# Per-tile layer norm before the expert matmuls moved from the Vector engine to the Scalar engine, with the mean column stored as a shift

A Trainium2 kernel in raw Bass, reviewed for correctness before it was run.

## The reference

~~~python
import numpy as np
import jax
import jax.numpy as jnp
def _softmax(x, axis=-1):
    return jax.nn.softmax(x, axis=axis)
def _gelu(x):
    return jax.nn.gelu(x, approximate=True)
def _silu(x):
    return jax.nn.silu(x)
def _sigmoid(x):
    return jax.nn.sigmoid(x)
def _layernorm(x, axis=-1, eps=1e-05):
    m = jnp.mean(x, axis=axis, keepdims=True)
    v = jnp.var(x, axis=axis, keepdims=True)
    return (x - m) / jnp.sqrt(v + eps)
def _scatter_add(tgt, idx, src, axis=0):
    return tgt.at[idx].add(src)
def _segment_sum(src, seg, n):
    return jax.ops.segment_sum(src, seg, n)
kernel_name = 'mk_flamingo_gated_d1_seqx_r8_c08eb0'
def setup_inputs(seed: int=0):
    np.random.seed(seed)
    _w = jnp.asarray
    def _rec_inputs():
        import jax
        import jax.numpy as jnp
        _rk = jax.random.key(seed)
        x = -0.0003929 + 0.9999 * jax.random.normal(jax.random.fold_in(_rk, 1), (64, 64, 128), jnp.float32)
        _lenS = 64 - jax.random.randint(jax.random.fold_in(_rk, 7), (64,), 0, max(1, 64 // 4) + 1, jnp.int32)
        _lenS2 = 64 - jax.random.randint(jax.random.fold_in(_rk, 8), (64,), 0, max(1, 64 // 4) + 1, jnp.int32)
        _ctx_512P = jax.random.normal(jax.random.fold_in(_rk, 11), (64, 16, 64), jnp.float32)
        _ctx_512c = jax.random.dirichlet(jax.random.fold_in(_rk, 511), 0.3 * jnp.ones((16,), jnp.float32), (64, 64))
        _ctx_512t = jnp.einsum('bsk,bkd->bsd', _ctx_512c, _ctx_512P)
        _ctx_512t = _ctx_512t * jax.lax.rsqrt(jnp.mean(jnp.square(_ctx_512t)) + 1e-12) * 0.953939
        ctx_512 = 4.13588e-05 + 0.999923 * (_ctx_512t + 0.3 * jax.random.normal(jax.random.fold_in(_rk, 611), (64, 64, 64), jnp.float32))
        _g = jax.random.normal(jax.random.fold_in(_rk, 9001), (2, 1), jnp.float32)
        _g = jnp.sign(_g) * jnp.maximum(jnp.abs(_g), 1.0) + (_g == 0) * 1.0
        g_xattn = _g[0]
        g_ffn = _g[1]
        return (x, ctx_512, g_xattn, g_ffn)
    x, ctx_512, g_xattn, g_ffn = _rec_inputs()
    def _L0_xattn_setup():
        import jax, jax.numpy as jnp
        import numpy as np
        B, LQ, LK = (8, 256, 256)
        QD, KD, VD = (128, 64, 64)
        key = jax.random.key(seed)
        ks = jax.random.split(key, 9)
        s = 0.02
        return {'query': jax.random.normal(ks[0], (B, LQ, QD), jnp.float32), 'key': jax.random.normal(ks[1], (B, LK, KD), jnp.float32), 'value': jax.random.normal(ks[2], (B, LK, VD), jnp.float32), 'Wq': jax.random.normal(ks[3], (QD, QD), jnp.float32) * s, 'bq': jnp.zeros((QD,), jnp.float32), 'Wk': jax.random.normal(ks[4], (KD, QD), jnp.float32) * s, 'bk': jnp.zeros((QD,), jnp.float32), 'Wv': jax.random.normal(ks[5], (VD, QD), jnp.float32) * s, 'bv': jnp.zeros((QD,), jnp.float32)}
    _L0_xattn_all = _L0_xattn_setup()
    _L0_xattn_in = {k: v for k, v in _L0_xattn_all.items() if k in ('Wq', 'bq', 'Wk', 'bk', 'Wv', 'bv')}
    del _L0_xattn_all
    def _L0_ffn_setup():
        import jax, jax.numpy as jnp
        import numpy as np
        B, S, H, FFN, E = (2, 256, 128, 512, 8)
        key = jax.random.key(seed)
        k0, k1, k2, k3 = jax.random.split(key, 4)
        return {'hidden_states': jax.random.normal(k0, (B, S, H), dtype=jnp.float32), 'Wr': jax.random.normal(k1, (H, E), dtype=jnp.float32) * 0.02, 'br': jnp.zeros((E,), dtype=jnp.float32), 'W1': jax.random.normal(k2, (E, H, FFN), dtype=jnp.float32) * 0.02, 'W2': jax.random.normal(k3, (E, FFN, H), dtype=jnp.float32) * 0.02}
    _L0_ffn_all = _L0_ffn_setup()
    _L0_ffn_in = {k: v for k, v in _L0_ffn_all.items() if k in ('Wr', 'br', 'W1', 'W2')}
    del _L0_ffn_all
    return {'x': x, 'ctx_512': ctx_512, 'g_xattn': g_xattn, 'g_ffn': g_ffn, 'L0_xattn_Wq': _L0_xattn_in['Wq'], 'L0_xattn_bq': _L0_xattn_in['bq'], 'L0_xattn_Wk': _L0_xattn_in['Wk'], 'L0_xattn_bk': _L0_xattn_in['bk'], 'L0_xattn_Wv': _L0_xattn_in['Wv'], 'L0_xattn_bv': _L0_xattn_in['bv'], 'L0_ffn_Wr': _L0_ffn_in['Wr'], 'L0_ffn_br': _L0_ffn_in['br'], 'L0_ffn_W1': _L0_ffn_in['W1'], 'L0_ffn_W2': _L0_ffn_in['W2']}
def reference(x, ctx_512, g_xattn, g_ffn, L0_xattn_Wq, L0_xattn_bq, L0_xattn_Wk, L0_xattn_bk, L0_xattn_Wv, L0_xattn_bv, L0_ffn_Wr, L0_ffn_br, L0_ffn_W1, L0_ffn_W2):
    import jax
    import jax.numpy as jnp
    def _L0_xattn_ref(query, key, value, Wq, bq, Wk, bk, Wv, bv):
        import jax, jax.numpy as jnp
        import numpy as np
        B, LQ, LK = (8, 256, 256)
        QD, KD, VD = (128, 64, 64)
        q = jnp.einsum('bld,de->ble', query, Wq) + bq
        k = jnp.einsum('bld,de->ble', key, Wk) + bk
        v = jnp.einsum('bld,de->ble', value, Wv) + bv
        scores = jnp.einsum('bqe,bke->bqk', q, k)
        attn = jax.nn.softmax(scores, axis=-1)
        out = jnp.einsum('bqk,bke->bqe', attn, v)
        return out
    def _L0_ffn_ref(hidden_states, Wr, br, W1, W2):
        import jax, jax.numpy as jnp
        import numpy as np
        B, S, H, FFN, E = (2, 256, 128, 512, 8)
        b, s, h = hidden_states.shape
        x = hidden_states.reshape(-1, h)
        route = jax.nn.sigmoid(x @ Wr + br)
        max_prob = jnp.max(route, axis=1, keepdims=True)
        max_ind = jnp.argmax(route, axis=1)
        out = jnp.zeros_like(x)
        n_experts = Wr.shape[1]
        for e in range(n_experts):
            mask = (max_ind == e)[:, None].astype(x.dtype)
            y = jax.nn.gelu(x @ W1[e], approximate=False) @ W2[e]
            out = out + mask * y
        out = out * max_prob
        return out.reshape(b, s, h)
    x = x + jnp.tanh(g_xattn[0]) * _L0_xattn_ref(_layernorm(x, axis=-1), ctx_512, ctx_512, L0_xattn_Wq, L0_xattn_bq, L0_xattn_Wk, L0_xattn_bk, L0_xattn_Wv, L0_xattn_bv)
    x = x + jnp.tanh(g_ffn[0]) * _L0_ffn_ref(_layernorm(x, axis=-1), L0_ffn_Wr, L0_ffn_br, L0_ffn_W1, L0_ffn_W2)
    return x
_drawn_inputs = setup_inputs
def setup_inputs(seed=0):
    import zlib
    import numpy as np
    out = dict(_drawn_inputs(seed))
    spreads = {'L0_xattn_bq': (0.0, 0.8),
     'L0_xattn_bk': (0.0, 0.8),
     'L0_xattn_bv': (0.0, 0.1),
     'L0_ffn_br': (0.0, 0.284)}
    factors = {'L0_xattn_Wq': 5.022, 'L0_xattn_Wk': 4.58}
    for name, (base, spread) in spreads.items():
        noise = np.random.default_rng([zlib.crc32(name.encode()), seed]).standard_normal(out[name].shape)
        drawn = base * np.exp(spread * noise) if base else spread * noise
        out[name] = jnp.asarray(drawn.astype(out[name].dtype))
    for name, factor in factors.items():
        out[name] = (out[name] * factor).astype(out[name].dtype)
    return out
~~~

## The kernel before

This version passed the check below.

Parts that the change does not touch are left out, as marked.

~~~python
from contextlib import ExitStack
import concourse.bass as bass
from concourse import mybir
P = 128
F32 = mybir.dt.float32
BF16 = mybir.dt.bfloat16
I32 = mybir.dt.int32
ALU = mybir.AluOpType
ACT = mybir.ActivationFunctionType
AX = mybir.AxisListType
LN_EPS = 1e-5
GT = 4
RING = 6
DEEP = 4
NORMED = 4
ROUTED = 8
VALUES = ROUTED
MEAN, RSTD, SCALE, TOKEN, ROW = 128, 129, 130, 131, 132
def after(eng, s, g, each=1):
    if g >= 0:
        eng.wait_ge(s, (g + 1) * each)
def attention_moe(nc, x, ctx_in, g_xattn, g_ffn, Wq, bq, Wk, bk, Wv, bv, Wr, br, W1, W2, out):
    B, S, D = x.shape
    KD = ctx_in.shape[2]
    KA = KD + 1
    E, _, F = W1.shape
    WR_AT = 96
    WR_END = WR_AT + E
    QR = P
    XW = E + D
    VW = XW + 1
    N = B * S
    TILES = N // P
    NG = TILES // GT
    FC = F // P
    FFN_TILES = (N + E * (P - 1)) // P
    REGION = N + P
    STAGES = [(NG - 5, 5), (NG - 3, 13), (NG - 1, 21), (NG, FFN_TILES)]
    STAGE_TILES = [(0 if s == 0 else STAGES[s - 1][1], t) for s, (_, t) in enumerate(STAGES)]
    STAGE_OF_GROUP = [min(s for s, (groups, _) in enumerate(STAGES) if g < groups) for g in range(NG)]
    STAGE_AT = {groups: s for s, (groups, _) in enumerate(STAGES)}
    BATCHES = [(0, 0, 5), (1, 5, 4), (1, 9, 4), (2, 13, 4), (2, 17, 4), (3, 21, 6), (3, 27, 6), (3, 33, 6)]
    BATCH_AT = {first: i for i, (_, first, _) in enumerate(BATCHES)}
    BATCH_MIDDLE = {first + n // 2: i for i, (_, first, n) in enumerate(BATCHES)}
    LAST_STAGE = len(STAGES) - 1
    RSTD2_AT = {0: 1, 3: 2, 6: 3, 9: 4, 12: 5, 15: 6, 19: 7}
    RSTD1_AT, NORM_AT = 2, {4: 0, 5: 1}
    PAUSED = FFN_TILES - 8
    MOST = max(t1 - t0 for t0, t1 in STAGE_TILES)
    assert all(groups * GT * P - E * (P - 1) > (t - 1) * P for groups, t in STAGES[:-1])
    assert sum(n for _, _, n in BATCHES) == FFN_TILES and max(n for _, _, n in BATCHES) <= RING
    assert D == P and S == 64 and KD == 64 and GT * P == 512 and NG == 8 and F == 512
    assert (E - 1) * REGION // P + 1 < 256
    assert ROW == D + 4 and E == ROUTED and KA <= WR_AT and P - WR_AT == 32
    scratch = nc.dram_tensor("scratch", (E * REGION, ROW), F32, kind="Internal").ap()
    x_tok = x.rearrange("b s d -> (b s) d").rearrange("(t p) d -> p t d", p=P)
    ctx_tok = ctx_in.rearrange("b s d -> (b s) d").rearrange("(t p) d -> p t d", p=P)
    out_tok = out.rearrange("b s d -> (b s) d")
    with ExitStack() as stack:
        def sb(name, shape, dt=F32):
            return stack.enter_context(nc.sbuf_tensor(name, shape, dt))
        def sem(name):
            return stack.enter_context(nc.semaphore(name))
        def bank(name, n=1):
            return stack.enter_context(nc.psum_tensor(name, [P, n, 512], F32))
# ... lines 66 to 91 left out
        mv1 = sb("mv1", [P, TILES, 4])
        rows = sb("rows", [P, TILES, E + ROW])
        row_at = sb("row_at", [P, TILES], I32)
        ctx_sb = [sb(f"ctx_{g}", [P, GT, KA]) for g in range(NG)]
        stats1 = sb("stats1", [P, TILES, 6])
        stats2 = sb("stats2", [P, GT, 6])
        xn = [sb(f"xn_{i}", [P, GT, D]) for i in range(NORMED)]
        xnT = [sb(f"xnT_{i}", [P, GT * P]) for i in range(2)]
# ... lines 100 to 119 left out
        no_shift = sb("no_shift", [P, 1])
        pad_rows = sb("pad_rows", [P, ROW])
        tile_no = sb("tile_no", [1, MOST, E])
        tile_row = sb("tile_row", [1, MOST])
        ones_e = sb("ones_e", [1, E])
        weights_at = sb("weights_at", [1, FFN_TILES], I32)
        tile_at = sb("tile_at", [1, FFN_TILES], I32)
        counts = [sb(f"counts_{s}", [1, E]) for s in range(len(STAGES))]
        count_up = [sb(f"count_up_{s}", [1, E], I32) for s in range(len(STAGES))]
# ... lines 129 to 152 left out
        token_at = sb("token_at", [P, MOST], I32)
        tok = [sb(f"tok_{j}", [P, ROW]) for j in range(FFN_TILES)]
        tokn = [sb(f"tokn_{i}", [P, D]) for i in range(2)]
        toknT = [sb(f"toknT_{i}", [P, P]) for i in range(DEEP)]
        w1_now = [sb(f"w1_now_{i}", [P, F]) for i in range(DEEP)]
# ... lines 158 to 208 left out
        ROUTING = 5
# ... lines 210 to 214 left out
        starts_ready, repeats_ready, repeats_done, skip_ready = (
            sem("starts_ready"), sem("repeats_ready"), sem("repeats_done"), sem("skip_ready"))
        tok_in = [sem(f"tok_in{j}") for j in range(FFN_TILES)]
        tok_out = sem("tok_out")
        tokn_ready, toknT_copied, y_added = sem("tokn_ready"), sem("toknT_copied"), sem("y_added")
        toknT_done, h_done, y_done = sem("toknT_done"), sem("h_done"), sem("y_done")
        gelu_done, w1_copied = sem("gelu_done"), sem("w1_copied")
        def live(g):
            return 0 <= g < NG
        def x_of(g, t):
            return x_all[:, g * GT + t, E:XW]
        def group(g):
            return slice(g * GT, (g + 1) * GT)
        def column(g, c):
            return rows[:, group(g), E + c:E + c + 1]
        def prefix_ps(g):
            return pf_ps[0 if g < NG - 3 else 1]
        def norm_split(g):
            return (2, 2) if g < 2 else (0, GT) if g < 4 else (0, 2)
        def normed(g, engine):
            return sum((a, b - a, GT - b)[engine] for a, b in map(norm_split, range(g)))
        def lead(j):
            return 3 if j < 7 else 2
        block = stack.enter_context(nc.Block(no_gpsimd_drain=True))
        @block.sync
        def _(sp):
# ... lines 241 to 255 left out
            sp.dma_start(scratch.rearrange("(e r) c -> r e c", r=REGION)[0:P, :, :],
                         pad_rows[:].unsqueeze(1).broadcast_to([P, E, ROW])).then_inc(guards_written, 16)
            at_regs = [sp.alloc_register(f"tile{m}") for m in range(RING)]
            def read_places(first, n):
                sp.reg_load(at_regs[0:n], tile_at[0:1, first:first + n])
            def load_tiles(first, n):
                for u, r in enumerate(at_regs[0:n]):
                    at = sp.snap(r, min_val=0, max_val=E * REGION - P)
                    sp.dma_start(tok[first + u][:], scratch[bass.ds(at, P), :]).then_inc(tok_in[first + u], 16)
            for s in range(len(STAGES)):
                sp.wait_ge(table_ready, s + 1)
                for stage, first, n in BATCHES:
                    if stage == s:
# ... lines 269 to 273 left out
                        load_tiles(first, n)
            sp.wait_ge(tok_out, 16 * FFN_TILES)
        @block.gpsimd
        def _(pool):
# ... lines 278 to 310 left out
            def normalise_one(g, t):
# ... lines 312 to 314 left out
                nc.gpsimd.tensor_scalar(xn[g % NORMED][:, t, :], x_of(g, t), no_shift[:], mv1[:, at, 2:3],
                                        ALU.add, ALU.mult).then_inc(xn_ready_pool, 1)
            def normalise(g):
                for t in range(*norm_split(g)):
                    normalise_one(g, t)
            rstd1(0)
            nc.gpsimd.iota(rows[:, :, E + TOKEN:E + ROW].bitcast(I32), [[P, TILES]], base=0, channel_multiplier=1
                           ).then_inc(ids_ready, 1)
            nc.gpsimd.memset(pad_rows[:, 0:TOKEN], 0.0)
            nc.gpsimd.iota(pad_rows[:, TOKEN:ROW].bitcast(I32), [[0, 1]], base=N,
                           channel_multiplier=0).then_inc(pads_ready, 1)
            nc.gpsimd.iota(tile_no[:], [[1, MOST], [0, E]], base=0, channel_multiplier=0,
# ... lines 327 to 346 left out
            def rstd2(g):
                pool.wait_ge(ln2_stats, g + 1)
                nc.gpsimd.tensor_tensor(column(g, RSTD), column(g, RSTD), minus_half[:].unsqueeze(2), ALU.pow
                                        ).then_inc(rstd2_ready, 1)
            def scatter_rows(g, t):
                nc.gpsimd.indirect_dma_start(
                    out=scratch, out_offset=bass.IndirectOffsetOnAxis(ap=row_at[:, g * GT + t:g * GT + t + 1], axis=0),
                    in_=rows[:, g * GT + t, E:E + ROW], in_offset=None
                    ).then_inc(scattered[STAGE_OF_GROUP[g]], 16)
            rstd2(0)
# ... lines 357 to 365 left out
            def scatter_tile(j):
                pool.wait_ge(y_added, j + 1)
                t0 = STAGE_TILES[LAST_STAGE][0]
                at = tok[j][:, TOKEN:ROW].bitcast(I32) if j < t0 else token_at[:, j - t0:j - t0 + 1]
                nc.gpsimd.indirect_dma_start(
                    out=out_tok, out_offset=bass.IndirectOffsetOnAxis(ap=at, axis=0),
                    in_=tok[j][:, 0:D], in_offset=None, bounds_check=N - 1, oob_is_err=False).then_inc(tok_out, 16)
            pool.wait_ge(ids_ready, 1)
            for at in range(NG * GT):
# ... lines 375 to 385 left out
                else:
                    pause()
            for j in range(FFN_TILES):
                scatter_tile(j)
                if j < PAUSED:
                    pause()
        @block.scalar
        def _(act):
# ... lines 394 to 415 left out
            def normalise(g):
                act.wait_ge(rstd1_ready, g + 1)
                after(act, xnT_done, g - NORMED)
                for t in range(norm_split(g)[1], GT):
                    at = g * GT + t
                    nc.scalar.activation(xn[g % NORMED][:, t, :], x_of(g, t), ACT.Identity, scale=mv1[:, at, 2:3]
                                         ).then_inc(xn_ready_act, 1)
            def copy_xnT(g):
# ... lines 424 to 427 left out
                act.wait_ge(ctxT_done, g + 1)
                after(act, scores_done, g - 3)
                after(act, v_done, g - 3)
                nc.scalar.copy(ctxT[g % 3][:].rearrange("c p b t k -> c p t b k"),
                               bank_x[0:KA, :].rearrange("c (p t b k) -> c p t b k", p=GT // 2, t=2, b=2)
                               ).then_inc(ctxT_copied, 1)
            def copy_qT(g):
                act.wait_ge(qT_done, g + 1)
                after(act, scores_done, g - 2)
                after(act, routeT_done, g - 2)
                nc.scalar.activation(qT[g % 2][:], bank_q[0:QR, :], ACT.Identity, bias=bqk_sb[:, 0:1]
                                     ).then_inc(qT_copied, 1)
            def copy_v(g):
                act.wait_ge(v_done, g + 1)
                after(act, attn_done, g - 2)
                nc.scalar.copy(values[g % 2][:].rearrange("p (b t) c -> p b t c", b=2), v_ps).then_inc(v_copied, 1)
            def copy_probsT(g):
                act.wait_ge(probsT_done, g + 1)
                after(act, attn_done, g - 2)
                nc.scalar.copy(probsT[g % 2][:], pT_ps).then_inc(probsT_copied, 1)
            def exp_scores(g):
                after(act, probsT_done, g - 2)
                act.wait_ge(max_done, g + 1)
                for t in range(GT):
                    last = nc.scalar.activation(probs[g % 2][:, t, :], s_ps[:, t, :], ACT.Exp,
                                                bias=minus_max[g % 2][:, t:t + 1])
                last.then_inc(probs_ready, 1)
            def tanh_logits(g):
                act.wait_ge(logits_ready, g + 1)
                after(act, onehot_ready, g - 2)
                nc.scalar.activation(tanh_half[g % 2][:], logits[g % 2][:], ACT.Tanh, scale=0.5).then_inc(tanh_ready, 1)
            def gelu(j):
                act.wait_ge(h_done, j + 1)
                after(act, y_done, j - DEEP)
                nc.scalar.activation(hT[j % DEEP][:], h_ps[j % DEEP], ACT.Gelu).then_inc(gelu_done, 1)
            copy_ctxT(0)
            normalise(0)
            copy_xnT(0)
            act.wait_ge(gates_spread, 1)
            nc.scalar.activation(tanh_gates[:], gates_ps, ACT.Tanh).then_inc(gates_ready, 1)
            act.wait_ge(folded_copied, 2)
            copy_qT(0)
            copy_ctxT(1)
            normalise(1)
            for k in range(NG):
                exp_scores(k)
                if k == 0:
                    copy_xnT(1)
                    copy_v(0)
                    copy_ctxT(2)
                else:
                    if live(k + 2):
                        copy_ctxT(k + 2)
                    if k == 3:
                        tanh_logits(1)
                    copy_v(k)
                copy_probsT(k)
                if live(k + 1):
                    copy_qT(k + 1)
                if live(k + 2):
                    copy_xnT(k + 2)
                if k == 1:
                    tanh_logits(0)
                if live(k + 3):
                    normalise(k + 3)
                if k > 3:
                    tanh_logits(k - 2)
                if k == NG - 2:
                    act.wait_ge(expert_w_in, 16 * 2)
                    copy_w1(0)
                    copy_w1(1)
            nc.scalar.activation(gelu_table[:], tanh_gates[:], ACT.Gelu)
            copy_w1(2)
            copy_w1(3)
            for j in range(FFN_TILES):
                gelu(j)
                if j == 1:
                    tanh_logits(NG - 2)
                if j == 3:
                    tanh_logits(NG - 1)
                if j + DEEP < FFN_TILES:
                    copy_w1(j + DEEP)
        @block.vector
        def _(dve):
            def layer_stats1(g, then_variance=True):
                dve.wait_ge(x_in[g], 16)
                for t in range(g * GT, (g + 1) * GT):
                    last = nc.vector.bn_stats(stats1[:, t, :], x_all[:, t, E:XW])
                last.then_inc(bn1, 1)
                dve.wait_ge(bn1, g + 1)
                for t in range(g * GT, (g + 1) * GT):
                    last = nc.vector.bn_aggr(mv1[:, t, 0:2], stats1[:, t, :])
                last.then_inc(aggregated1, 1)
                if then_variance:
                    variance1(g)
            def variance1(g):
                dve.wait_ge(aggregated1, g + 1)
                var = mv1[:, group(g), 1:2]
                nc.vector.tensor_scalar(var, var, LN_EPS, None, ALU.add).then_inc(ln1_stats, 1)
            def normalise(g):
                dve.wait_ge(rstd1_ready, g + 1)
                for t in range(0, norm_split(g)[0]):
                    at = g * GT + t
                    nc.vector.tensor_scalar(xn[g % NORMED][:, t, :], x_of(g, t), mv1[:, at, 2:3], None, ALU.mult
                                            ).then_inc(xn_ready_dve, 1)
            def std1(g):
                var, rstd, std = (mv1[:, group(g), c:c + 1] for c in (1, 2, 3))
                dve.wait_ge(rstd1_ready, g + 1)
                nc.vector.tensor_tensor(std, var, rstd, ALU.mult).then_inc(std1_ready, 1)
            def transpose_weights():
                dve.wait_ge(wT_ready, 1)
# ... lines 539 to 548 left out
            def scale_weights():
                dve.wait_ge(value_w_in, 32)
                dve.wait_ge(gates_ready, 1)
                nc.vector.tensor_scalar(wvg_sb[:, E:XW], wv_sb[:], tanh_gates[0:KA, 0:1], None, ALU.mult
                                        ).then_inc(wvg_scaled, 1)
                nc.vector.tensor_scalar(half_gate[:], tanh_gates[:, 1:2], 0.5, None, ALU.mult)
                nc.vector.memset(wvg_sb[0:KD, XW:VW], 0.0)
                nc.vector.memset(wvg_sb[KD:KA, XW:VW], 1.0).then_inc(wvg_ones, 1)
            def transpose_value_weights():
                dve.wait_ge(wvgT_done, 1)
                nc.vector.tensor_copy(wvgT_sb[:], wvgT_ps).then_inc(wvgT_copied, 1)
            def fold_value_weights():
                dve.wait_ge(wvgr_done, 1)
                nc.vector.tensor_copy(wvg_sb[:, 0:E], wvgr_ps).then_inc(wvgr_copied, 1)
            def row_maxima(g):
                dve.wait_ge(scores_done, g + 1)
                after(dve, probs_ready, g - 2)
                nc.vector.tensor_reduce(minus_max[g % 2][:], s_ps, AX.X, ALU.max, negate=True).then_inc(max_done, 1)
            wide = [P, GT, E]
            def route_x(g):
                dve.wait_ge(routeT_done, g + 1)
                dve.wait_ge(std1_ready, g + 1)
                nc.vector.tensor_tensor(x_all[:, group(g), 0:E], l1_ps[:, :, 0:E], mv1[:, group(g), 3:4].broadcast_to(wide),
                                        ALU.mult).then_inc(x_routed, 1)
            def place_of_group(g):
                dve.wait_ge(prefix_done, g + 1)
                nc.vector.tensor_tensor(place_of[:], prefix_ps(g), onehot[g % 2][:], ALU.mult).then_inc(place_done, 1)
            def place_rows(g):
                dve.wait_ge(place_done, g + 1)
                with nc.allow_low_precision(reason="whole numbers below 2**24 are exact"):
                    nc.vector.tensor_reduce(row_at[:, group(g)], place_of[:], AX.X, ALU.add).then_inc(placed, 1)
            def scale_logits(g):
                dve.wait_ge(rstd2_ready, g + 1)
                nc.vector.tensor_tensor(scaled[:], rows[:, group(g), 0:E], column(g, RSTD).broadcast_to(wide), ALU.mult
                                        ).then_inc(scaled_done, 1)
            def bias_logits(g):
                dve.wait_ge(scaled_done, g + 1)
                after(dve, tanh_ready, g - 2)
                nc.vector.tensor_tensor(logits[g % 2][:], scaled[:], br_sb[:].unsqueeze(1).broadcast_to(wide), ALU.add
                                        ).then_inc(logits_ready, 1)
            def sums(g):
                dve.wait_ge(attn_done, g + 1)
                nc.vector.reciprocal(inv_sum[:], o_ps[:, :, :, XW:VW]).then_inc(sums_done, 1)
            def residual(g, t):
                at = g * GT + t
                return nc.vector.scalar_tensor_tensor(
                    out=rows[:, at, 0:XW], in0=o_ps[:, t % 2, t // 2, 0:XW], scalar=inv_sum[:, t % 2, t // 2, :],
                    in1=x_all[:, at, :], op0=ALU.mult, op1=ALU.add)
            def sums_ready(g):
                dve.wait_ge(x_routed, g + 1)
                dve.wait_ge(sums_done, g + 1)
            def residual_last(g):
                residual(g, GT - 1).then_inc(x2_ready, 1)
                dve.wait_ge(x2_ready, g + 1)
            def bn_stats2(g, t):
                return nc.vector.bn_stats(stats2[:, t, :], rows[:, g * GT + t, E:XW])
            def bn_aggr2(g, t):
                return nc.vector.bn_aggr(rows[:, g * GT + t, E + MEAN:E + SCALE], stats2[:, t, :])
            def choose(c, step):
                if not live(c):
                    return
                if step == 0:
                    dve.wait_ge(tanh_ready, c + 1)
                    nc.vector.tensor_reduce(route_max[:], tanh_half[c % 2][:], AX.X, ALU.max).then_inc(routing, 1)
                    return
                if step == 5:
                    dve.wait_ge(onehot_ready, c + 1)
                else:
                    dve.wait_ge(routing, c * ROUTING + min(step, ROUTING))
                if step == 1:
                    nc.vector.tensor_tensor(is_max[:], tanh_half[c % 2][:], route_max[:].broadcast_to(wide), ALU.is_equal
                                            ).then_inc(routing, 1)
                if step == 2:
                    nc.vector.tensor_tensor(rank_max[:], is_max[:], first_wins[:], ALU.mult).then_inc(routing, 1)
                    nc.vector.tensor_scalar(column(c, SCALE), route_max[:], 1.0, half_gate[:], ALU.add, ALU.mult)
                if step == 3:
                    nc.vector.tensor_reduce(best[:], rank_max[:], AX.X, ALU.max).then_inc(routing, 1)
                if step == 4:
                    after(dve, prefix_done, c - 2)
                    nc.vector.tensor_tensor(onehot[c % 2][:], rank_max[:], best[:].broadcast_to(wide), ALU.is_equal
                                            ).then_inc(onehot_ready, 1)
                if step == 5:
                    nc.vector.tensor_reduce(group_sum[:], onehot[c % 2][:].rearrange("p t e -> p e t"), AX.X, ALU.add
                                            ).then_inc(routing, 1)
                if step == 6:
                    after(dve, prefix_done, c - 1)
                    nc.vector.tensor_tensor(so_far[(c + 1) % 2][:], so_far[c % 2][:], group_sum[:], ALU.add
                                            ).then_inc(summed, 1)
            def stats2_of(s, t):
# ... lines 638 to 647 left out
            def variance2(s):
                if live(s):
                    dve.wait_ge(aggregated2, s + 1)
                    nc.vector.tensor_scalar(column(s, RSTD), column(s, RSTD), LN_EPS, None, ALU.add
                                            ).then_inc(ln2_stats, 1)
            def choose_and_stats(c, s, residual_at=None):
# ... lines 654 to 689 left out
            def count_left(s):
                linked()
                nc.vector.tensor_tensor(taken_step[:], taken[s][:, 1:E + 1], taken[s][:, 0:E], ALU.subtract)
                link(nc.vector.tensor_tensor(left[:], n_tiles[:], taken[s][:, 0:E], ALU.subtract))
            def sum_tiles(s):
                linked()
                nc.vector.tensor_scalar(region_step[:], taken_step[:], float(P), float(REGION), ALU.mult, ALU.add)
                link(nc.vector.tensor_tensor_scan(end_tile[:, 1:E + 1], ones_e[:], left[:], 0.0, ALU.mult, ALU.add))
            def pass_experts(s):
                tiles = STAGE_TILES[s][1] - STAGE_TILES[s][0]
                deep = [1, tiles, E]
                linked()
                nc.vector.scalar_tensor_tensor(out=row_step[:], in0=left[:], scalar=float(-P), in1=region_step[:],
                                               op0=ALU.mult, op1=ALU.add)
                nc.vector.scalar_tensor_tensor(out=first_row[:, 0:tiles], in0=taken[s][:, 0:1].broadcast_to([1, tiles]),
                                               scalar=float(P), in1=tile_row[:, 0:tiles], op0=ALU.mult, op1=ALU.add)
                link(nc.vector.tensor_tensor(passed[:, 0:tiles, :], end_tile[:, 1:E + 1].unsqueeze(1).broadcast_to(deep),
                                             tile_no[:, 0:tiles, :], ALU.is_le))
            def move_rows(s):
# ... lines 709 to 712 left out
                link(nc.vector.tensor_tensor(moved[:, 0:tiles, :], passed[:, 0:tiles, :],
                                             row_step[:].unsqueeze(1).broadcast_to(deep), ALU.mult))
            def place_tiles(s):
                t0, t1 = STAGE_TILES[s]
                tiles = t1 - t0
                linked()
                nc.vector.tensor_scalar(weights_at[:, t0:t1], expert[:, 0:tiles], float(E - 1), float(F), ALU.min, ALU.mult)
                link(nc.vector.tensor_reduce(moved_rows[:, 0:tiles], moved[:, 0:tiles, :], AX.X, ALU.add))
                linked()
# ... lines 722 to 727 left out
            def take_tiles(s):
# ... lines 729 to 731 left out
                linked()
                link(nc.vector.tensor_tensor(taken_now[:], end_capped[:, 1:E + 1], end_capped[:, 0:E], ALU.subtract))
                linked()
                link(nc.vector.tensor_tensor(taken[s + 1][:, 0:E], taken[s][:, 0:E], taken_now[:], ALU.add))
            def find_last_rows():
# ... lines 737 to 739 left out
                linked()
                link(nc.vector.tensor_tensor(last_step[:], last_at[:, 1:E + 1], last_at[:, 0:E], ALU.subtract))
                linked()
                link(nc.vector.tensor_tensor(last_moved[:, 0:tiles, :], passed[:, 0:tiles, :],
                                             last_step[:].unsqueeze(1).broadcast_to(deep), ALU.mult))
                linked()
                link(nc.vector.tensor_reduce(last_row[:, 0:tiles], last_moved[:, 0:tiles, :], AX.X, ALU.add))
            def shift_last_tiles():
                t0, t1 = STAGE_TILES[LAST_STAGE]
                tiles = t1 - t0
                linked()
                nc.vector.scalar_tensor_tensor(out=starts[:, 0:tiles], in0=last_row[:, 0:tiles], scalar=last_at[:, 0:1],
                                               in1=unshifted[:, 0:tiles], op0=ALU.add, op1=ALU.min
                                               ).then_inc(starts_ready, 1)
                dve.wait_ge(starts_ready, 1)
                nc.vector.tensor_copy(tile_at[:, t0:t1], starts[:, 0:tiles]).then_inc(table_ready, 1)
                nc.vector.tensor_tensor(repeats[:, 0:tiles], unshifted[:, 0:tiles], starts[:, 0:tiles], ALU.subtract
                                        ).then_inc(repeats_ready, 1)
            def find_repeats():
                tiles = STAGE_TILES[LAST_STAGE][1] - STAGE_TILES[LAST_STAGE][0]
                dve.wait_ge(repeats_done, 1)
                nc.vector.tensor_scalar(skip[:, 0:tiles], repeats_ps, row_no[:], float(N), ALU.is_gt, ALU.mult
                                        ).then_inc(skip_ready, 1)
                dve.wait_ge(skip_ready, 1)
            def mask_repeats(j):
                t0 = STAGE_TILES[LAST_STAGE][0]
                if t0 <= j < FFN_TILES:
                    if j == t0:
                        find_repeats()
                    dve.wait_ge(tok_in[j], 16)
                    nc.vector.tensor_tensor(token_at[:, j - t0:j - t0 + 1], tok[j][:, TOKEN:ROW].bitcast(I32),
                                            skip[:, j - t0:j - t0 + 1], ALU.max)
            def normalise_tile(j):
                if j < FFN_TILES:
                    dve.wait_ge(tok_in[j], 16)
                    after(dve, toknT_done, j - 2)
                    nc.vector.tensor_scalar(tokn[j % 2][:], tok[j][:, 0:D], tok[j][:, MEAN:RSTD], tok[j][:, RSTD:SCALE],
                                            ALU.subtract, ALU.mult).then_inc(tokn_ready, 1)
            def copy_transposed(j):
                if j < FFN_TILES:
                    dve.wait_ge(toknT_done, j + 1)
                    after(dve, h_done, j - DEEP)
                    nc.vector.tensor_copy(toknT[j % DEEP][:], tT_ps).then_inc(toknT_copied, 1)
            def residual2(j):
                dve.wait_ge(y_done, j + 1)
                nc.vector.scalar_tensor_tensor(out=tok[j][:, 0:D], in0=y_ps[j % 2], scalar=tok[j][:, SCALE:TOKEN],
                                               in1=tok[j][:, 0:D], op0=ALU.mult, op1=ALU.add).then_inc(y_added, 1)
            nc.vector.memset(filler[:], 1.0).then_inc(filler_ready, 1)
            layer_stats1(0)
            transpose_weights()
            normalise(0)
            fold_weights()
            layer_stats1(1)
            copy_centred()
            scale_weights()
            layer_stats1(2)
            normalise(1)
            transpose_value_weights()
            dve.wait_ge(consts_ready, 1)
            dve.wait_ge(route_b_in, 16)
            for k in range(NG):
                std1(k)
                if k == 1:
                    sums(0)
                    route_x(1)
                    sums_ready(0)
                    residual(0, 0)
                    residual(0, 1)
                    row_maxima(1)
# ... lines 809 to 883 left out
                if k == NG - 2:
                    count_left(0)
                stats2_of(k - 1, 3)
                if k == 3:
                    choose(1, 0)
                if k == NG - 2:
                    sum_tiles(0)
                aggregate2(k - 1, 0)
                aggregate2(k - 1, 1)
                if k == 3:
                    choose(1, 1)
                if k > 3:
                    scale_logits(k - 2)
                aggregate2(k - 1, 2)
                aggregate2(k - 1, 3)
                if k == 3:
                    choose(1, 2)
                    choose(1, 3)
                if k > 3:
                    bias_logits(k - 2)
                variance2(k - 1)
                if k == 3:
                    choose(1, 4)
                    choose(1, 5)
                    choose(1, 6)
                if k == NG - 2:
                    pass_experts(0)
                    move_rows(0)
                    place_tiles(0)
                if k == NG - 1:
                    take_tiles(0)
            normalise_tile(0)
            sums(NG - 1)
            sums_ready(NG - 1)
            residual(NG - 1, 0)
            copy_transposed(0)
            residual(NG - 1, 1)
            normalise_tile(1)
            choose(NG - 3, 0)
            residual(NG - 1, 2)
            choose(NG - 3, 1)
            residual_last(NG - 1)
            choose(NG - 3, 2)
            copy_transposed(1)
            choose(NG - 3, 3)
            normalise_tile(2)
            choose(NG - 3, 4)
            stats2_of(NG - 1, 0)
            choose(NG - 3, 5)
            stats2_of(NG - 1, 1)
            choose(NG - 3, 6)
            stats2_of(NG - 1, 2)
            copy_counts(1)
            stats2_of(NG - 1, 3)
            copy_transposed(2)
            aggregate2(NG - 1, 0)
            aggregate2(NG - 1, 1)
            normalise_tile(3)
            aggregate2(NG - 1, 2)
            aggregate2(NG - 1, 3)
            count_tiles(1)
            place_of_group(NG - 3)
            variance2(NG - 1)
            place_rows(NG - 3)
            count_left(1)
            scale_logits(NG - 2)
            copy_transposed(3)
            bias_logits(NG - 2)
            sum_tiles(1)
            normalise_tile(4)
            pass_experts(1)
            for j in range(FFN_TILES):
                residual2(j)
                if j == 1:
                    count_tiles(2)
                    scale_logits(NG - 1)
                    count_left(2)
                    bias_logits(NG - 1)
                    sum_tiles(2)
                    choose(NG - 1, 0)
                    pass_experts(2)
                    choose(NG - 1, 1)
                    normalise_tile(5)
                    choose(NG - 1, 2)
                    move_rows(2)
                for n in range(j + lead(j), j + 1 + lead(j + 1)):
                    copy_transposed(n + 1)
                    if j > 0:
                        normalise_tile(n + 2)
                if j == 0:
                    move_rows(1)
                    choose(NG - 2, 0)
                    choose(NG - 2, 1)
                    place_tiles(1)
                    choose(NG - 2, 2)
                    choose(NG - 2, 3)
                    choose(NG - 2, 4)
                    choose(NG - 2, 5)
                    choose(NG - 2, 6)
                    take_tiles(1)
                    place_of_group(NG - 2)
                    place_rows(NG - 2)
                    copy_counts(2)
                if j == 1:
                    choose(NG - 1, 3)
                    choose(NG - 1, 4)
                    choose(NG - 1, 5)
                    choose(NG - 1, 6)
                    place_tiles(2)
                    take_tiles(2)
                if j == 2:
                    place_of_group(NG - 1)
                    place_rows(NG - 1)
                    copy_counts(3)
                if j == 3:
                    count_tiles(3)
                    count_left(3)
                    sum_tiles(3)
                    pass_experts(3)
                if j == 4:
# ... lines 1004 to 1010 left out
        def _(pe):
# ... lines 1012 to 1111 left out
            def transpose_tile(j):
                if j < FFN_TILES:
                    pe.wait_ge(tokn_ready, j + 1)
                    after(pe, toknT_copied, j - 1)
                    nc.tensor.transpose(tT_ps, tokn[j % 2][:], ident[:]).then_inc(toknT_done, 1)
            def up(j):
                if j < FFN_TILES:
                    pe.wait_ge(toknT_copied, j + 1)
                    pe.wait_ge(w1_copied, j + 1)
# ... lines 1121 to 1208 left out
            pe.wait_ge(counts_copied, 2)
            for j in range(FFN_TILES):
                if j in BATCH_MIDDLE and BATCH_MIDDLE[j] + 1 < len(BATCHES):
                    experts_of(BATCH_MIDDLE[j] + 1)
# ... lines 1213 to 1238 left out
_INS = ["x", "ctx_512", "g_xattn", "g_ffn", "L0_xattn_Wq", "L0_xattn_bq", "L0_xattn_Wk", "L0_xattn_bk",
        "L0_xattn_Wv", "L0_xattn_bv", "L0_ffn_Wr", "L0_ffn_br", "L0_ffn_W1", "L0_ffn_W2"]
def kernel(**inputs):
# ... lines 1242 to 1247 left out
    for name in _INS:
        a = _np.ascontiguousarray(inputs[name])
        arrays[f"in_{name}_dram"] = a
        args.append(nc.dram_tensor(f"in_{name}_dram", a.shape, _mybir.dt.from_np(a.dtype), kind="ExternalInput").ap())
    shape = _np.shape(inputs["x"])
    args.append(nc.dram_tensor("out_0_dram", shape, _mybir.dt.float32, kind="ExternalOutput").ap())
    attention_moe(nc, *args)
    r = _run(nc, [arrays], core_ids=[0])
    return r.results[0]["out_0_dram"]
~~~

## The change

The Vector engine carries much of the load in the FFN phase, so the normalisation of each gathered 128-token tile moves to the Scalar engine as one Identity activation with per-partition scale and bias. To make that form possible, `scale_logits` turns the stored mean into `-mean * rstd` in place, and that value travels with the row through the scratch tensor in the renamed `SHIFT` column. The Scalar engine normalises two tiles ahead of `gelu(j)`, and the Vector engine keeps the transposed copies, routing and residuals.

~~~diff
--- before.py
+++ after.py
@@ -14,9 +14,9 @@
 DEEP = 4
 NORMED = 4
 ROUTED = 8
 VALUES = ROUTED
-MEAN, RSTD, SCALE, TOKEN, ROW = 128, 129, 130, 131, 132
+SHIFT, RSTD, SCALE, TOKEN, ROW = 128, 129, 130, 131, 132
 def after(eng, s, g, each=1):
     if g >= 0:
         eng.wait_ge(s, (g + 1) * each)
 def attention_moe(nc, x, ctx_in, g_xattn, g_ffn, Wq, bq, Wk, bk, Wv, bv, Wr, br, W1, W2, out):
@@ -455,8 +455,14 @@
             def tanh_logits(g):
                 act.wait_ge(logits_ready, g + 1)
                 after(act, onehot_ready, g - 2)
                 nc.scalar.activation(tanh_half[g % 2][:], logits[g % 2][:], ACT.Tanh, scale=0.5).then_inc(tanh_ready, 1)
+            def normalise_tile(j):
+                if j < FFN_TILES:
+                    act.wait_ge(tok_in[j], 16)
+                    after(act, toknT_done, j - 2)
+                    nc.scalar.activation(tokn[j % 2][:], tok[j][:, 0:D], ACT.Identity, bias=tok[j][:, SHIFT:RSTD],
+                                         scale=tok[j][:, RSTD:SCALE]).then_inc(tokn_ready, 1)
             def gelu(j):
                 act.wait_ge(h_done, j + 1)
                 after(act, y_done, j - DEEP)
                 nc.scalar.activation(hT[j % DEEP][:], h_ps[j % DEEP], ACT.Gelu).then_inc(gelu_done, 1)
@@ -495,12 +501,15 @@
                 if k == NG - 2:
                     act.wait_ge(expert_w_in, 16 * 2)
                     copy_w1(0)
                     copy_w1(1)
+            normalise_tile(0)
             nc.scalar.activation(gelu_table[:], tanh_gates[:], ACT.Gelu)
+            normalise_tile(1)
             copy_w1(2)
             copy_w1(3)
             for j in range(FFN_TILES):
+                normalise_tile(j + 2)
                 gelu(j)
                 if j == 1:
                     tanh_logits(NG - 2)
                 if j == 3:
@@ -580,8 +589,10 @@
             def scale_logits(g):
                 dve.wait_ge(rstd2_ready, g + 1)
                 nc.vector.tensor_tensor(scaled[:], rows[:, group(g), 0:E], column(g, RSTD).broadcast_to(wide), ALU.mult
                                         ).then_inc(scaled_done, 1)
+                nc.vector.scalar_tensor_tensor(out=column(g, SHIFT), in0=column(g, SHIFT), scalar=-1.0,
+                                               in1=column(g, RSTD), op0=ALU.mult, op1=ALU.mult)
             def bias_logits(g):
                 dve.wait_ge(scaled_done, g + 1)
                 after(dve, tanh_ready, g - 2)
                 nc.vector.tensor_tensor(logits[g % 2][:], scaled[:], br_sb[:].unsqueeze(1).broadcast_to(wide), ALU.add
@@ -602,9 +613,9 @@
                 dve.wait_ge(x2_ready, g + 1)
             def bn_stats2(g, t):
                 return nc.vector.bn_stats(stats2[:, t, :], rows[:, g * GT + t, E:XW])
             def bn_aggr2(g, t):
-                return nc.vector.bn_aggr(rows[:, g * GT + t, E + MEAN:E + SCALE], stats2[:, t, :])
+                return nc.vector.bn_aggr(rows[:, g * GT + t, E + SHIFT:E + SCALE], stats2[:, t, :])
             def choose(c, step):
                 if not live(c):
                     return
                 if step == 0:
@@ -768,14 +779,8 @@
                         find_repeats()
                     dve.wait_ge(tok_in[j], 16)
                     nc.vector.tensor_tensor(token_at[:, j - t0:j - t0 + 1], tok[j][:, TOKEN:ROW].bitcast(I32),
                                             skip[:, j - t0:j - t0 + 1], ALU.max)
-            def normalise_tile(j):
-                if j < FFN_TILES:
-                    dve.wait_ge(tok_in[j], 16)
-                    after(dve, toknT_done, j - 2)
-                    nc.vector.tensor_scalar(tokn[j % 2][:], tok[j][:, 0:D], tok[j][:, MEAN:RSTD], tok[j][:, RSTD:SCALE],
-                                            ALU.subtract, ALU.mult).then_inc(tokn_ready, 1)
             def copy_transposed(j):
                 if j < FFN_TILES:
                     dve.wait_ge(toknT_done, j + 1)
                     after(dve, h_done, j - DEEP)
@@ -911,23 +916,20 @@
                     move_rows(0)
                     place_tiles(0)
                 if k == NG - 1:
                     take_tiles(0)
-            normalise_tile(0)
             sums(NG - 1)
             sums_ready(NG - 1)
             residual(NG - 1, 0)
             copy_transposed(0)
             residual(NG - 1, 1)
-            normalise_tile(1)
             choose(NG - 3, 0)
             residual(NG - 1, 2)
             choose(NG - 3, 1)
             residual_last(NG - 1)
             choose(NG - 3, 2)
             copy_transposed(1)
             choose(NG - 3, 3)
-            normalise_tile(2)
             choose(NG - 3, 4)
             stats2_of(NG - 1, 0)
             choose(NG - 3, 5)
             stats2_of(NG - 1, 1)
@@ -937,9 +939,8 @@
             stats2_of(NG - 1, 3)
             copy_transposed(2)
             aggregate2(NG - 1, 0)
             aggregate2(NG - 1, 1)
-            normalise_tile(3)
             aggregate2(NG - 1, 2)
             aggregate2(NG - 1, 3)
             count_tiles(1)
             place_of_group(NG - 3)
@@ -949,9 +950,8 @@
             scale_logits(NG - 2)
             copy_transposed(3)
             bias_logits(NG - 2)
             sum_tiles(1)
-            normalise_tile(4)
             pass_experts(1)
             for j in range(FFN_TILES):
                 residual2(j)
                 if j == 1:
@@ -962,15 +962,12 @@
                     sum_tiles(2)
                     choose(NG - 1, 0)
                     pass_experts(2)
                     choose(NG - 1, 1)
-                    normalise_tile(5)
                     choose(NG - 1, 2)
                     move_rows(2)
                 for n in range(j + lead(j), j + 1 + lead(j + 1)):
                     copy_transposed(n + 1)
-                    if j > 0:
-                        normalise_tile(n + 2)
                 if j == 0:
                     move_rows(1)
                     choose(NG - 2, 0)
                     choose(NG - 2, 1)
~~~

## The check

The check is the build for the chip, then a run in the instruction-level simulator with its race detector on. The run must end, and the outputs must be finite and agree with the reference within bounds. The ways it can end:

A. it passes
B. a data race: two accesses to the same memory (SBUF, PSUM or DRAM) that nothing orders, a PSUM bank conflict among them
C. a semaphore race: a wait that different increments can meet, or an increment or clear that is not ordered with a wait and can change what the wait sees
D. deadlock or hang: instructions wait on each other for ever, whether the build finds the cycle, the simulator stops, or the run times out
E. NaN or inf turns up in an output or on the way
F. wrong values: finite, but they differ from the reference by more than the check allows
G. a read of memory that was never written or still holds another tile's data, or an access out of bounds
H. the build refuses the kernel: no space, an operand or instruction that the hardware rules do not allow, or a check of the builder such as low-precision accumulation
I. the chip stops the program with an error

## The review, before the run

**SHIFT column.** `bn_aggr2` writes mean and variance. `variance2` waits on `aggregated2`, Pool's `rstd2` waits on `ln2_stats`, and `scale_logits` waits on `rstd2_ready`, so both inputs of the new `scalar_tensor_tensor` are ordered. It carries no increment, but later Vector increments up to `placed` follow it before the row is scattered. The unsignalled `column(c, SCALE)` write in `choose` already relies on the same pattern. Safe.

**Numerics.** `rstd*x + (-mean*rstd)` equals `(x-mean)*rstd` up to fp32 rounding. Pad rows hold zeros in `0:TOKEN`, so they still normalise to 0. Shapes are `[P, GT, 1]` throughout, and bias and scale are `[P, 1]` fp32. Safe.

**tok[j].** The Vector engine no longer waits on `tok_in[j]` for early tiles. `residual2(j)` waits on `y_done`, which follows `tokn_ready`, which follows the Scalar engine's `act.wait_ge(tok_in[j], 16)`. The overwrite of `tok[j][:, 0:D]` also comes after the activation has read it. Safe by transitivity, which `scatter_tile` already uses.

**tokn and tokn_ready.** There are two buffers, guarded by `after(act, toknT_done, j - 2)`. There are 39 increments from one engine for 39 waits: tiles 0 and 1 before the loop, 2 to 38 inside it, the rest cut by `j < FFN_TILES`. Safe.

**Program order across engines.** This deserves the least trust, because a step from the Vector queue now sits in the in-order Scalar queue behind other waits.

Scalar order after the group loop:
- `normalise_tile(0)`, `normalise_tile(1)`, `copy_w1(2)`, `copy_w1(3)`
- j=0: `normalise_tile(2)`, `gelu(0)`, `copy_w1(4)`
- j=1: `normalise_tile(3)`, `gelu(1)`, `tanh_logits(6)`, `copy_w1(5)`
- j=2: `normalise_tile(4)`, ...

Vector order:
- before the loop: `copy_transposed(0)` to `copy_transposed(3)`
- j=0: `residual2(0)`. Then `range(j + lead(j), j + 1 + lead(j + 1))` is `range(3, 4)`, so `copy_transposed(4)`. Only then come `move_rows(1)`, `choose(6, 0)`, `choose(6, 1)` and `place_tiles(1)`.

`copy_transposed(4)` waits for `toknT_done >= 5`. That needs `transpose_tile(4)`, which waits for `tokn_ready >= 5`, the increment of `normalise_tile(4)`. On the Scalar engine that stands behind `copy_w1(5)`.

`copy_w1(5)` fills the expert's W1 for tile 5, the first tile of stage 1: `STAGES` puts tiles 5 to 12 there, and `BATCHES` has `(1, 5, 4)`. Its offset is `weights_at[5]`, written only by `place_tiles(1)`. The body of `copy_w1` is not shown. A version that passed must make the Scalar queue wait for that table entry before it selects the expert.

The cycle is: Vector `copy_transposed(4)` → PE `transpose_tile(4)` → Scalar `normalise_tile(4)` → Scalar `copy_w1(5)` → Vector `place_tiles(1)` → Vector `copy_transposed(4)`.

The earlier version had no such cycle. Its Vector engine ran `normalise_tile(4)` before the loop, so `copy_transposed(4)` needed nothing from the Scalar engine's j=1 trip. `copy_w1(5)` could then wait for the table while the Vector engine went on to build it.

**Nearby orders that do work.** `choose(6, 0)` needs `tanh_logits(6)`, which precedes `copy_w1(5)`. `copy_transposed(3)` needs `normalise_tile(3)`, after `gelu(0)`; that is fine if PE issues `up(0)` before `transpose_tile(3)`, in lines not shown. `choose(7, 0)` at Vector j=1 needs `tanh_logits(7)` at Scalar j=3, whose tiles are already transposed. None of these breaks the cycle.

**Earlier failures.** Nothing in the new operands looks illegal to the builder. No unordered access was found before the point where the engines stop.

A 5%, B 3%, C 1%, D 87%, E 0.5%, F 1.5%, G 0.5%, H 1%, I 0.5%.

Forecast: D

## The result

The version deadlocked.

~~~text
DeadlockException: Deadlock detected!
simulate(): machine quiescent with 5 timeline(s) still parked — deadlock:
  core 0 I-112: parked on SemWait { wait: SyncWait { sync_type: semaphore, id: 192, ant_name: Some("table_ready"), wait_mode: sem_ge_imm, wait_value: Some(2), wait_reg: None }, receive_overhead_ns: 0 }
  core 0 I-1136: parked on SemWait { wait: SyncWait { sync_type: semaphore, id: 192, ant_name: Some("table_ready"), wait_mode: sem_ge_imm, wait_value: Some(2), wait_reg: None }, receive_overhead_ns: 4 }
  core 0 I-2232: parked on SemWait { wait: SyncWait { sync_type: semaphore, id: 240, ant_name: Some("toknT_done"), wait_mode: sem_ge_imm, wait_value: Some(5), wait_reg: None }, receive_overhead_ns: 11 }
  core 0 I-3211: parked on SemWait { wait: SyncWait { sync_type: semaphore, id: 237, ant_name: Some("tokn_ready"), wait_mode: sem_ge_imm, wait_value: Some(5), wait_reg: None }, receive_overhead_ns: 12 }
  core 0 I-600: parked on SemWait { wait: SyncWait { sync_type: semaphore, id: 181, ant_name: Some("placed"), wait_mode: sem_ge_imm, wait_value: Some(7), wait_reg: None }, receive_overhead_ns: 8 }
  Core 0: ACT waits for DVE, DVE waits for PE, PE waits for ACT.
  Core 0: ACT is stuck at I-1136 (TensorLoad, kernel.py:408): table_ready (Sem192) is 1 and must be >= 2. DVE I-2245 (TensorTensor, kernel.py:734) would add 1, but comes 8 instructions after I-2232, where DVE is stuck; 2 more instructions would add to it.
  Core 0: DVE is stuck at I-2232 (EventSemaphore, just before kernel.py:787): toknT_done (Sem240) is 4 and must be >= 5. PE I-3212 (Matmult, kernel.py:1113) would add 1, but comes 1 instruction after I-3211, where PE is stuck; 34 more instructions would add to it.
  Core 0: PE is stuck at I-3211 (EventSemaphore, just before kernel.py:1113): tokn_ready (Sem237) is 4 and must be >= 5. ACT I-1153 (Activation, kernel.py:463) would add 1, but comes 5 instructions after I-1136, where ACT is stuck; 34 more instructions would add to it.
  Core 0: PL is stuck at I-600 (RegisterMove, just before kernel.py:352): placed (Sem181) is 6 and must be >= 7. DVE I-2268 (TensorReduce, kernel.py:588) would add 1, but comes 21 instructions after I-2232, where DVE is stuck; 1 more instruction would add to it.
  Core 0: SP is stuck at I-112 (TensorLoad, kernel.py:260): table_ready (Sem192) is 1 and must be >= 2. DVE I-2245 (TensorTensor, kernel.py:734) would add 1, but comes 8 instructions after I-2232, where DVE is stuck; 2 more instructions would add to it.
~~~

## The repair

A later version passed the same check. Against the failing version:

~~~diff
--- before.py
+++ after.py
@@ -501,25 +501,26 @@
                 if k == NG - 2:
                     act.wait_ge(expert_w_in, 16 * 2)
                     copy_w1(0)
                     copy_w1(1)
             normalise_tile(0)
             nc.scalar.activation(gelu_table[:], tanh_gates[:], ACT.Gelu)
             normalise_tile(1)
             copy_w1(2)
             copy_w1(3)
+            normalise_tile(2)
             for j in range(FFN_TILES):
-                normalise_tile(j + 2)
                 gelu(j)
                 if j == 1:
                     tanh_logits(NG - 2)
                 if j == 3:
                     tanh_logits(NG - 1)
+                normalise_tile(j + 3)
                 if j + DEEP < FFN_TILES:
                     copy_w1(j + DEEP)
         @block.vector
         def _(dve):
             def layer_stats1(g, then_variance=True):
                 dve.wait_ge(x_in[g], 16)
                 for t in range(g * GT, (g + 1) * GT):
                     last = nc.vector.bn_stats(stats1[:, t, :], x_all[:, t, E:XW])
                 last.then_inc(bn1, 1)
~~~

## Which parts matter

Each of these was run through the same check:

- only the part of the repair at lines 510 to 511 (from `for j in range(FFN_TILES):`) of the failing version: deadlocked, as before
- only the part of the repair at lines 517 to 517 (from `if j + DEEP < FFN_TILES:`) of the failing version: failed with a data race ("RaceCondition: Single-core race (core 0) / WRITE(tokn_1) without proper synchronization with prior op WRITE(tokn_1) which is Activation instruction #110, but this WRITE is only synchronized with Activation instructions through #105. / Prior Instruction I-1123 : ACT Activation wait:S[toknT_done]>=2 out=[dt.float32@tokn_1_set:[[128, 128], [1, 128]]] in=[dt.float32@tok_3_set:[[132, 128], [1, 128]], dt.float32@tok_3_set+128:[[132, 128], [1, 1]], dt.float32@tok_3_set+129:[[132, 128], [1, 1]], 0] func=ActivationFunctionType.Identity  update:S[tokn_ready]++1")

## Why

**The fault.** Two places in the Scalar queue together close a ring: the loop calls `normalise_tile(j + 2)` at its top, and `copy_w1(j + DEEP)` stands at its end. Normalising tile 4 therefore comes after copying the weights of tile 5.

Scalar order, counted out:
- before the loop: `normalise_tile(0)`, `normalise_tile(1)`, `copy_w1(2)`, `copy_w1(3)`
- j = 0: `normalise_tile(2)`, `gelu(0)`, `copy_w1(4)`
- j = 1: `normalise_tile(3)`, `gelu(1)`, `tanh_logits(6)`, `copy_w1(5)`
- j = 2: `normalise_tile(4)`

Vector order: the transposed tiles 0 to 3 are copied before the loop. At j = 0 come `residual2(0)`, then `range(3, 4)`, which gives `copy_transposed(4)`, and after it `move_rows(1)` and `place_tiles(1)`.

**The message.**
- `tokn_ready` is 4, so tiles 0 to 3 are normalised and tile 4 is not. The Scalar engine is parked on a TensorLoad that needs `table_ready` at 2. Of the steps between those two normalisations, only `copy_w1(5)` starts a new stage, since `BATCHES` has `(1, 5, 4)`.
- The second `table_ready` increment belongs to `place_tiles(1)`. The tool puts it 8 instructions after the Vector engine's parked wait.
- That wait is `toknT_done >= 5`, in `copy_transposed(4)`. The transpose that would satisfy it is one instruction after PE's wait for `tokn_ready >= 5`.
- The fifth `tokn_ready` increment is the activation of `normalise_tile(4)`, behind the parked TensorLoad.

So the Scalar engine waits for Vector, Vector for PE, and PE for the Scalar engine. The sync queue (`table_ready`) and the Pool queue (`placed` at 7) wait on increments that also lie behind the Vector engine's stop. They are victims, not part of the ring.

In the version before, the Vector engine ran `normalise_tile(4)` ahead of its own loop. Tile 4's normalisation then did not stand behind the Scalar engine's table wait.

**The repair.** `normalise_tile(2)` moves ahead of the loop, and the loop call becomes `normalise_tile(j + 3)`, placed before `copy_w1(j + DEEP)`. At j = 1 the order is now `gelu(1)`, `tanh_logits(6)`, `normalise_tile(4)`, `copy_w1(5)`. The fifth `tokn_ready` increment no longer sits behind the table wait, so the ring is cut. This is a cure: every wait remains, and only the order of issue changes.

**The parts.** Neither works alone, because they are the two halves of one move.
- The first half inserts `normalise_tile(2)` and deletes the loop call. Tiles 3 to 38 are then never normalised, so a deadlock is bound to follow. Its message is not printed; a wait whose increment is never issued needs no ring, so it need not be the same stop.
- The second half keeps the old loop call as well. Tile 3 is then normalised at the end of j = 0 and again at the top of j = 1. Both writes of `tokn[1]` wait only for `tok_in[3]` and `toknT_done >= 2`, so nothing orders the second after the first write, which is the pair reported, or after PE's use of it. The race report names `tokn_1`, with the earlier write reading `tok_3`. That race comes from the half repair and was not in the failing version.

The SHIFT arithmetic and the activation's scale and bias are untouched by the repair, and the later version passes with them.

**Not settled.** The body of `copy_w1` and PE's issue order are left out. No run tells whether a distance of three is needed: calling `normalise_tile(4)` ahead of `copy_w1(5)` in some other way was not run.

## On a chip

Yes, the chip would hang, because the ring consists of semaphore waits in in-order queues whose increments all stand behind one another. This rests on the code's order and on the Trainium skill's "Debugging Trainium Hangs", which lists an unsatisfiable set of semaphore waits as a cause of kernel hangs; no chip run is shown.

## The review in hindsight

The review was right in letter and in cause. The deciding step was writing out both queues trip by trip and finding that on the Vector engine `copy_transposed(4)` comes before `place_tiles(1)`: "Only then come `move_rows(1)`, `choose(6, 0)`, `choose(6, 1)` and `place_tiles(1)`."

The link that could not be read was the table wait inside `copy_w1`. The review inferred it from the fact that `weights_at[5]` is written only by `place_tiles(1)` and that the earlier version passed. The tool confirmed it: the Scalar engine is parked on a TensorLoad for `table_ready >= 2`.

The three-engine ring it named is the one reported. Its count for tile 3 also held, with `tokn_ready` and `toknT_done` both at 4. The parked sync and Pool queues were not mentioned, but they follow from the Vector engine's stop.

## What to carry to other kernels

When a step moves from one in-order engine queue to another, it inherits every wait in front of it there. Write out both queues with tile numbers and compare how far ahead the consumer asks with how far ahead the new producer has gone. Look hardest at the first trip of a new stage, where a table wait appears that earlier trips do not meet. When a software-pipeline distance changes, move the prologue call and the loop call together: half the move can skip items or issue some twice.
